# A change to a kernel

A Trainium2 kernel in raw Bass. Each change is traced through the code before it is run; then its result is given, and at the end why.

## The inputs

From the reference program:

~~~python
kernel_name = 'mk_xattn_seq_d2_seqx_r8_2ecdf2'
~~~

The reference program's inputs, by name, type and shape:

~~~text
x: float32 [64, 128, 128]
ctx_1024: float32 [64, 77, 128]
mask_Bx1xSxS2_ff0: float32 [64, 1, 128, 77]
mask_1x1xSxS2_ff0: float32 [1, 1, 128, 77]
mask_1xSxS2_bk1: bool [1, 128, 77]
L0_xattn_ln1_w: float32 [128]
L0_xattn_ln2_w: float32 [128]
L0_xattn_Wq: float32 [128, 1024]
L0_xattn_Wk: float32 [128, 256]
L0_xattn_Wv: float32 [128, 256]
L0_xattn_Wo: float32 [1024, 128]
L0_xattn_Wgate: float32 [128, 512]
L0_xattn_Wup: float32 [128, 512]
L0_xattn_Wdown: float32 [512, 128]
L1_xattn_position_encoding: float32 [1, 512, 128]
L1_xattn_content_bias: float32 [16, 64]
L1_xattn_position_bias: float32 [16, 64]
L1_xattn_segment_encoding: float32 [2, 16, 64]
L1_xattn_segment_bias: float32 [16, 64]
L1_xattn_Wq: float32 [128, 16, 64]
L1_xattn_Wk: float32 [128, 16, 64]
L1_xattn_Wv: float32 [128, 16, 64]
L1_xattn_Wr: float32 [128, 16, 64]
L1_xattn_Wo: float32 [128, 16, 64]
L1_xattn_ln1_gamma: float32 [128]
L1_xattn_ln1_beta: float32 [128]
L1_xattn_W1: float32 [128, 512]
L1_xattn_b1: float32 [512]
L1_xattn_W2: float32 [512, 128]
L1_xattn_b2: float32 [128]
L1_xattn_ln2_gamma: float32 [128]
L1_xattn_ln2_beta: float32 [128]
~~~

## The kernel

This version passes the check below. Parts that the changes do not touch are left out, as marked.

~~~python
from contextlib import ExitStack
import concourse.bass as bass
from concourse import mybir
F32 = mybir.dt.float32
U8 = mybir.dt.uint8
ALU = mybir.AluOpType
ACT = mybir.ActivationFunctionType
AX = mybir.AxisListType
B, S, C, H = 64, 128, 77, 128
NH, D = 16, 64
CC = NH // 2
GKV = 4
FF = 512
FC = FF // 128
J = S + C - 1
CW1 = C + 1
VW = D + 1
# ... lines 18 to 23 left out
def at_least(eng, sem, value):
    if isinstance(value, int) and value <= 0:
        return
    eng.wait_ge(sem, value)
def upto_last(count):
    return min(count, B) if isinstance(count, int) else count
# ... lines 30 to 35 left out
def by_pairs(eng, first, end, step):
    with eng.Fori(first // 2, end // 2) as half:
        for k in range(2):
            step(2 * half + (first % 2 + k), (first + k) % 2)
# ... lines 40 to 43 left out
def layer0(nc, d, x1T, ident, ps, halfneg):
    with ExitStack() as ctx:
# ... lines 46 to 53 left out
        wd = sb("wd", [128, FC, H])
# ... lines 55 to 57 left out
        XC = [sb(f"XC{p}", [128, 2, H]) for p in range(2)]
        XT = [sb(f"XT{p}", [128, S]) for p in range(2)]
        CT = [sb(f"CT{p}", [128, C]) for p in range(2)]
# ... lines 61 to 65 left out
        rstd = [sb(f"rstd{p}", [128, 2]) for p in range(2)]
# ... lines 67 to 70 left out
        VA = [sb(f"VA{p}", [C, GKV, VW]) for p in range(2)]
        QA = sb("QA", [128, NH, D])
        QB = sb("QB", [128, NH, D])
        QT = sb("QT", [128, CC, S])
# ... lines 75 to 81 left out
        XP = sb("XP", [128, H])
# ... lines 83 to 90 left out
        HT = sb("HT", [128, FC, S])
# ... lines 92 to 99 left out
        q_parts, q_roped, k_parts, k_roped = sem("q_parts"), sem("q_roped"), sem("k_parts"), sem("k_roped")
        qt_ready, kt_ready, qt_out, kt_out = sem("qt_ready"), sem("kt_ready"), sem("qt_out"), sem("kt_out")
        s_ready, s_masked, s_max, s_centred, p_ready = (sem(n) for n in ("s_ready", "s_masked", "s_max", "s_centred", "p_ready"))
        pt_ready, pt_out, pt_out_v = sem("pt_ready"), sem("pt_out"), sem("pt_out_v")
        pv_ready, sum_inv, a_ready = sem("pv_ready"), sem("sum_inv"), sem("a_ready")
        at_ready, at_out, wo_ready, xp_ready = sem("at_ready"), sem("at_out"), sem("wo_ready"), sem("xp_ready")
        sq2_ready, mean2_ready, rstd2_ready, hn_ready = (sem(n) for n in ("sq2_ready", "mean2_ready", "rstd2_ready", "hn_ready"))
        hnt_ready, hnt_out, gate_ready, up_ready = (sem(n) for n in ("hnt_ready", "hnt_out", "gate_ready", "up_ready"))
        tanh_ready, silu_ready, ht_ready = sem("tanh_ready"), sem("silu_ready"), sem("ht_ready")
        down_ready, x1t_out = sem("down_ready"), sem("x1t_out")
# ... lines 110 to 112 left out
        def _(sp):
            def load(b, p):
# ... lines 115 to 120 left out
                sp.dma_start(XT[p][:, :], d["xT"][b, :, :]).then_inc(x_in[p], 16)
                sp.dma_start(CT[p][:, :], d["ctxT"][:, b, :]).then_inc(x_in[p], 16)
# ... lines 123 to 133 left out
            sp.dma_start(wd[:, :, :], d["wd"]).then_inc(w_in, 16)
# ... lines 135 to 140 left out
            by_pairs(sp, 2, B, both)
        @block.tensor
        def _(pe):
            def project(f, p):
                at_least(pe, x_in[p], 40 * (f - p) + 80)
                at_least(pe, s_masked, 2 * f)
                for k in range(2):
                    mm = nc.tensor.matmul(ps[:, k, :], XT[p][:, :], wq[:, k * 512:(k + 1) * 512], start=True, stop=True)
                mm.then_inc(q_ready, 1)
            def project_kv(f, p):
                at_least(pe, xp_ready, f - 1)
# ... lines 152 to 158 stand in the diff
                for g, bank in enumerate((3, 4, 5, 7)):
                    for n in range(4 * g, 4 * g + 4):
                        mm = nc.tensor.transpose(ps[0:C, bank, (n % 4) * S:(n % 4 + 1) * S], P[:, n, :], ident[:, :])
                    mm.then_inc(pt_ready, 1)
            def transpose_normed(e):
                pe.wait_ge(hn_ready, e + 1)
                nc.tensor.transpose(ps[:, 6, 0:S], HN[:, :], ident[:, :]).then_inc(hnt_ready, 1)
            def gate_up(e):
                pe.wait_ge(hnt_out, e + 1)
                for k in range(FC):
                    mm = nc.tensor.matmul(ps[:, 6, k * S:(k + 1) * S], wgu[:, k * 128:(k + 1) * 128], HNT[:, :],
                                          start=True, stop=True)
                mm.then_inc(gate_ready, 1)
                at_least(pe, pt_out_v, upto_last(e + 2))
                for k in range(FC):
                    mm = nc.tensor.matmul(ps[:, 7, k * S:(k + 1) * S], wgu[:, FF + k * 128:FF + (k + 1) * 128], HNT[:, :],
                                          start=True, stop=True)
                mm.then_inc(up_ready, 1)
            def weigh_values(m, p):
                pe.wait_ge(pt_out, 3 * (m + 1))
                pe.wait_ge(pt_out_v, m + 1)
                for k, (a, z) in enumerate(BANKS):
                    for n in range(a, z):
                        g = n // 4
# ... lines 183 to 210 stand in the diff
                                                  KT[64 * u:64 * u + 64, k, :], start=True, stop=True)
                    mm.then_inc(s_ready, 1)
            def transpose_attn(m):
                pe.wait_ge(a_ready, 3 * (m + 1))
                for k in range(2):
                    for c in range(4 * k, 4 * k + 4):
                        mm = nc.tensor.transpose(ps[:, 3 + k, (c % 4) * S:(c % 4 + 1) * S],
                                                 A[:, c * 128:(c + 1) * 128], ident[:, :])
# ... lines 219 to 227 stand in the diff
                    mm = nc.tensor.matmul(ps[:, 2, 0:H], AT[:, c, :], wo[:, c, :], start=(c == 0), stop=(c == CC - 1))
                mm.then_inc(wo_ready, 1)
            def step(t, p, front=True, mid=True, end=True):
# ... lines 231 to 252 stand in the diff
            pe.wait_ge(w_scaled, 3)
            step(-1, 1, mid=False, end=False)
            step(0, 0, end=False)
            step(1, 1)
            step(2, 0)
            by_pairs(pe, 3, B - 1, step)
# ... lines 259 to 261 left out
        def _(act):
            def kv_evict(f, p):
# ... lines 264 to 267 left out
                nc.scalar.activation(KS[:, :], ps[0:C, 2, 0:GKV * D], ACT.Copy, scale=rstd[p][0:C, 1:2])
                nc.scalar.activation(VA[p][:, :, 0:D], ps[0:C, 2, GKV * D:].rearrange("c (g d) -> c g d", g=GKV),
                                     ACT.Copy, scale=rstd[p][0:C, 1:2]).then_inc(kv_out, 1)
            def probs_evict(m):
                for g, bank in enumerate((3, 4, 5)):
# ... lines 273 to 275 left out
                    nc.scalar.copy(PT[:, 4 * g:4 * g + 4, :], ps[0:C, bank, :].rearrange("c (n q) -> c n q", n=4)).then_inc(pt_out, 1)
            def normed_evict(e):
                act.wait_ge(hnt_ready, e + 1)
                at_least(act, up_ready, e)
                nc.scalar.copy(HNT[:, :], ps[:, 6, 0:S]).then_inc(hnt_out, 1)
            def tanh(e):
# ... lines 282 to 294 stand in the diff
                    nc.scalar.activation(P[:, 8 * k:8 * k + 8, :], P[:, 8 * k:8 * k + 8, :], ACT.Exp).then_inc(p_ready, 1)
            def attn_evict(m):
                at_least(act, wo_ready, m)
                for k in range(2):
                    act.wait_ge(at_ready, 2 * m + k + 1)
# ... lines 300 to 320 stand in the diff
            step(-1, 1, mid=False, end=False)
            step(0, 0, end=False)
            step(1, 1)
            step(2, 0)
            by_pairs(act, 3, B - 1, step)
# ... lines 326 to 328 left out
        def _(dve):
            def mean_squares(f, p):
                at_least(dve, x_in[p], 40 * (f - p) + 80)
                at_least(dve, summed, f)
                nc.vector.tensor_tensor(sq[:, :, :], XC[p][:, :, :], XC[p][:, :, :], ALU.mult).then_inc(squared, 1)
                dve.wait_ge(squared, f + 1)
                nc.vector.tensor_reduce(ss[:, :], sq[:, :, :], AX.X, ALU.add).then_inc(summed, 1)
                dve.wait_ge(summed, f + 1)
                at_least(dve, rstd_ready, f)
                nc.vector.tensor_scalar(ms[:, :], ss[:, :], 1.0 / H, EPS0, ALU.mult, ALU.add).then_inc(mean_ready, 1)
            def scaled_rope(f, p):
                dve.wait_ge(rstd_ready, f + 1)
                at_least(dve, q_parts, f)
                nc.vector.tensor_scalar(rope_s[:, :], rope_q[:, :], rstd[p][:, 0:1], None, ALU.mult).then_inc(rope_s_ready, 1)
            def rope(f):
# ... lines 344 to 350 left out
                nc.vector.tensor_tensor(QB[:, :, D // 2:], q[:, :, 0:D // 2], bcast_mid(rope_s[:, D + D // 2:], NH),
                                        ALU.mult).then_inc(q_parts, 1)
            def probs_evict(m):
                dve.wait_ge(pt_ready, 4 * (m + 1))
                at_least(dve, pv_ready, m)
                nc.vector.tensor_copy(PT[:, 12:16, :], ps[0:C, 7, :].rearrange("c (n q) -> c n q", n=4)).then_inc(pt_out_v, 1)
            def silu(e):
                dve.wait_ge(tanh_ready, e + 1)
                at_least(dve, ht_ready, e)
                nc.vector.scalar_tensor_tensor(SG[:, :], TH[:, :], 1.0, ps[:, 6, :], ALU.add, ALU.mult).then_inc(silu_ready, 1)
                dve.wait_ge(silu_ready, e + 1)
                dve.wait_ge(up_ready, e + 1)
                at_least(dve, down_ready, e)
                nc.vector.tensor_tensor(HT[:, :, :].rearrange("p k q -> p (k q)"), SG[:, :], ps[:, 7, :], ALU.mult).then_inc(ht_ready, 1)
            def normalise(m):
                dve.wait_ge(pv_ready, m + 1)
                at_least(dve, a_ready, 3 * m)
                for k, (a, z) in enumerate(BANKS):
                    o = ps[:, 3 + k, 0:(z - a) * VW].rearrange("p (n d) -> p n d", d=VW)
                    nc.vector.reciprocal(RS[:, a:z].unsqueeze(2), o[:, :, D:VW]).then_inc(sum_inv, 1)
                at_least(dve, at_ready, 2 * m)
                for k, (a, z) in enumerate(BANKS):
                    o = ps[:, 3 + k, 0:(z - a) * VW].rearrange("p (n d) -> p n d", d=VW)
                    dve.wait_ge(sum_inv, 3 * m + k + 1)
                    nc.vector.tensor_tensor(A[:, a * D:z * D].rearrange("p (n d) -> p n d", d=D), o[:, :, 0:D],
                                            bcast_last(RS[:, a:z], D), ALU.mult).then_inc(a_ready, 1)
            def mask_max(f, p):
                at_least(dve, pt_ready, 4 * f)
                at_least(dve, s_centred, 2 * f)
                for k in range(2):
                    dve.wait_ge(s_ready, 2 * f + k + 1)
# ... lines 382 to 384 left out
                    nc.vector.tensor_tensor(P[:, 8 * k:8 * k + 8, :].rearrange("p (k n) c -> p k n c", k=2), sc, mk,
                                            ALU.add).then_inc(s_masked, 1)
                for k in range(2):
                    dve.wait_ge(s_masked, 2 * f + k + 1)
                    nc.vector.tensor_reduce(MX[:, 8 * k:8 * k + 8], P[:, 8 * k:8 * k + 8, :], AX.X, ALU.max).then_inc(s_max, 1)
            def residual_norm(m, p):
# ... lines 391 to 393 left out
                nc.vector.tensor_tensor(XP[:, :], ps[:, 2, 0:H], XR[p][:, :], ALU.add).then_inc(xp_ready, 1)
                dve.wait_ge(xp_ready, m + 1)
                nc.vector.tensor_tensor(sq2[:, :], XP[:, :], XP[:, :], ALU.mult).then_inc(sq2_ready, 1)
                dve.wait_ge(sq2_ready, 2 * m + 1)
                nc.vector.tensor_reduce(ss2[:, :], sq2[:, :], AX.X, ALU.add).then_inc(sq2_ready, 1)
# ... lines 399 to 403 left out
            def step(t, p, front=True, mid=True, end=True, more=True):
                if front:
                    rope(t + 1)
                if mid:
                    probs_evict(t)
                if end:
                    silu(t - 1)
                if mid:
                    normalise(t)
                if front:
                    mask_max(t + 1, 1 - p)
                    if more:
                        mean_squares(t + 2, p)
                if mid:
                    residual_norm(t, p)
                if front and more:
                    scaled_rope(t + 2, p)
            for p in range(2):
                last = nc.vector.memset(XC[p][:, :, :], 0.0)
            last.then_inc(pads, 1)
            for p in range(2):
                last = nc.vector.memset(VA[p][:, :, :], 1.0)
# ... lines 426 to 475 left out
            def step(t, p, front=True, mid=True, more=True):
                if front:
                    rope_keys(t + 1)
                    rope_sum(t + 1)
                    centre(t + 1)
                    if more:
                        rstd_x(t + 2, p)
                if mid:
                    rstd_mlp(t)
# ... lines 485 to 494 left out
def prepare1(nc, d, t, ident, ones, ps):
    MT, GM, WT, U, DW, DC, ctxT = t["MT"], t["GM"], t["WT"], t["U"], t["DW"], t["DC"], t["ctxT"]
# ... lines 497 to 633 left out
def position_terms(nc, t, bd, x1T, ps):
    GM, WT, U = t["GM"], t["WT"], t["U"]
    with ExitStack() as ctx:
# ... lines 637 to 643 left out
        stored = [sem(f"stored{p}") for p in range(2)]
# ... lines 645 to 650 left out
        def _(act):
            def step(k, p):
                at_least(act, g_ready, 3 * (k - 1))
                nc.scalar.copy(xq[p][:, :, :], x1T[:, :, bass.ds(2 * k, 2)].rearrange("p b s -> p s b")).then_inc(xq_ready, 1)
            loop(act, step)
        @block.tensor
        def _(pe):
            def step(k, p):
                pe.wait_ge(xq_ready, k + 1)
                at_least(pe, w_added, 3 * (k - 1))
                for g, (a, z) in enumerate(BANKS):
                    nc.tensor.matmul(ps[:, 3 * p + g, 0:(z - a) * CW1], xq[p][:, :, :].rearrange("p s b -> p (s b)"),
                                     GM[:, a:z, bass.ds(S - 2 - 2 * k, CW1)], start=True, stop=True).then_inc(g_ready, 1)
            loop(pe, step)
        @block.vector
        def _(dve):
            def step(k, p):
                at_least(dve, stored[p], 16 * (k - p))
                for g, (a, z) in enumerate(BANKS):
                    dve.wait_ge(g_ready, 3 * k + g + 1)
                    nc.vector.tensor_tensor(ev[p][:, a:z, :], ps[:, 3 * p + g, 0:(z - a) * CW1].rearrange("p (n c) -> p n c", c=CW1),
                                            WT[:, a:z, bass.ds(S - 2 - 2 * k, CW1)], ALU.add).then_inc(w_added, 1)
            loop(dve, step)
        @block.gpsimd
        def _(pool):
            def step(k, p):
                pool.wait_ge(w_added, 3 * k + 3)
                nc.gpsimd.tensor_tensor(ev[p][:, :, :], ev[p][:, :, :], U[:, :, :], ALU.add).then_inc(u_added, 1)
            loop(pool, step)
        @block.sync
        def _(sp):
            def step(k, p):
                dma_after(sp, u_added, k + 1)
                for s in range(2):
                    sp.dma_start(bd[:, 2 * k + s, :], ev[p][64 * s:64 * s + 64, :, :].rearrange("b n c -> b (n c)")).then_inc(stored[p], 16)
            loop(sp, step)
            for p in range(2):
                sp.wait_ge(stored[p], 32 * (S // 4))
def layer1(nc, d, t, bd, out, x1T, ident, ps, halfneg):
    MT, DW, DC, ctxT = t["MT"], t["DW"], t["DC"], t["ctxT"]
    with ExitStack() as ctx:
# ... lines 692 to 695 left out
        wv = sb("wv", [128, NH * D])
# ... lines 697 to 700 left out
        rows = sb("rows", [128, 5, H])
# ... lines 702 to 704 left out
        XT = [sb(f"XT{p}", [128, S]) for p in range(2)]
        CT = [sb(f"CT{p}", [128, C]) for p in range(2)]
        BD = [sb(f"BD{p}", [128, NH, CW1]) for p in range(2)]
        DS = sb("DS", [128, NH])
        T = sb("T", [128, NH, C])
        Z = sb("Z", [128, NH, 2, C])
        X1 = [sb(f"X1{p}", [128, H]) for p in range(2)]
        VA = [sb(f"VA{p}", [C, NH, VW]) for p in range(2)]
# ... lines 713 to 717 left out
        AT = sb("AT", [128, CC, S])
        Y = sb("Y", [128, 2, H])
        st = sb("st", [128, 2, 6])
        mv = sb("mv", [128, 2, 2])
        ve = sb("ve", [128, 2])
        rs = sb("rs", [128, 2])
        NRM = sb("NRM", [128, 2, H])
        Z1 = sb("Z1", [128, H])
        ZB = sb("ZB", [128, H])
        ZT = sb("ZT", [128, S])
        HT = sb("HT", [128, FC, S])
        OUT = [sb(f"OUT{p}", [128, H]) for p in range(2)]
        w_in, pads = sem("w_in"), sem("pads")
        bd_in = [sem(f"bd_in{p}") for p in range(2)]
# ... lines 732 to 739 stand in the diff
        @block.sync
        def _(sp):
            def load(b, p):
# ... lines 743 to 749 left out
            for tile, n in ((wv, "wv1"), (w1, "w1"), (b1, "b1"), (seg8, "seg"), (nm, "cmask")):
# ... lines 751 to 753 left out
            sp.dma_start(rows[:, :, :], d["rows"].partition_broadcast(128)).then_inc(w_in, 16)
            def step(b, p):
                load(b, p)
                store(b - 2, p)
            def store(b, p):
                dma_after(sp, e["out_ready"], b + 1)
                sp.dma_start(out[b, :, :], OUT[p][:, :]).then_inc(stored[p], 16)
            by_pairs(sp, 2, B, step)
            store(B - 2, 0)
            store(B - 1, 1)
            for p in range(2):
# ... lines 765 to 775 stand in the diff
                for k in range(3):
                    if part == 1:
                        pe.wait_ge(e["z_out"], 3 * f + k + 1)
# ... lines 779 to 782 left out
                                              ctxT[:, bass.ds(f, 2), :].rearrange("p b c -> p (b c)"), start=True, stop=True)
                    mm.then_inc(e["z_ready"], 1)
            def transpose_probs(m):
# ... lines 786 to 792 stand in the diff
                        mm = nc.tensor.transpose(ps[0:C, bank, (n % 4) * S:(n % 4 + 1) * S], P[:, n, :], ident[:, :])
                    mm.then_inc(e["pt_ready"], 1)
            def transpose_normed(b):
                pe.wait_ge(e["z1_ready"], b + 1)
                nc.tensor.transpose(ps[:, 6, 0:S], Z1[:, :], ident[:, :]).then_inc(e["zt_ready"], 1)
            def up(b):
                pe.wait_ge(e["zt_out"], b + 1)
                for k in range(FC):
                    mm = nc.tensor.matmul(ps[:, 6, k * S:(k + 1) * S], w1[:, k * 128:(k + 1) * 128], ZT[:, :], start=True, stop=True)
                mm.then_inc(e["h_ready"], 1)
            def weigh_values(m, p):
                pe.wait_ge(e["pt_out"], 3 * (m + 1))
                pe.wait_ge(e["pt_out_v"], m + 1)
                for k, (a, z) in enumerate(BANKS):
                    for n in range(a, z):
                        mm = nc.tensor.matmul(ps[:, 3 + k, (n - a) * VW:(n - a + 1) * VW], PT[:, n, :], VA[p][:, n, :],
# ... lines 809 to 821 stand in the diff
                    pe.wait_ge(e["z_out"], 3 * f + 6)
                else:
                    pe.wait_ge(e["s_added"], 3 * f)
                for k, (a, z) in enumerate(BANKS):
                    nc.tensor.matmul(ps[:, k, 0:(z - a) * C], XT[p][:, :], Z[:, a:z, p, :],
                                     start=True, stop=True).then_inc(e["s_ready"], 1)
            def transpose_attn(m):
                pe.wait_ge(e["a_ready"], 3 * (m + 1))
                for k in range(2):
                    for c in range(4 * k, 4 * k + 4):
                        mm = nc.tensor.transpose(ps[:, 3 + k, (c % 4) * S:(c % 4 + 1) * S], A[:, c * 128:(c + 1) * 128], ident[:, :])
                    mm.then_inc(e["at_ready"], 1)
            def down(b):
                pe.wait_ge(e["ht_out"], b + 1)
                for k in range(FC):
                    mm = nc.tensor.matmul(ps[:, 5, 0:H], HT[:, k, :], w2[:, k, :], start=(k == 0), stop=(k == FC - 1))
# ... lines 838 to 850 stand in the diff
                    transpose_probs(t)
                if front and p == 1:
                    fold_context(t + 1, 1)
                if end:
                    transpose_normed(t - 1)
                    up(t - 1)
# ... lines 857 to 864 stand in the diff
                    down(t - 1)
# ... lines 866 to 876 stand in the diff
        def _(act):
            def fetch(f, p):
                at_least(act, e["s_ready"], 3 * (f - 1))
                nc.scalar.copy(XT[p][:, :], x1T[:, f, :])
                nc.scalar.copy(CT[p][:, :], ctxT[:, f, :]).then_inc(e["xt_ready"], 1)
            def fold_evict(f, part):
                if part == 0:
                    at_least(act, e["s_ready"], 3 * f)
                for k in range(3 * part, 3 * part + 3):
                    a, z = Z_HEADS[k]
                    act.wait_ge(e["z_ready"], 3 * f + k + 1)
                    nc.scalar.copy(Z[:, a:z, :, :].rearrange("p n b c -> p (n b c)"), ps[:, k % 3, 0:(z - a) * 2 * C]) \
                        .then_inc(e["z_out"], 1)
            def probs_evict(m):
                for g, bank in enumerate((3, 4, 5)):
# ... lines 892 to 894 left out
                    nc.scalar.copy(PT[:, 4 * g:4 * g + 4, :], ps[0:C, bank, :].rearrange("c (n q) -> c n q", n=4)).then_inc(e["pt_out"], 1)
            def normed_evict(b):
                act.wait_ge(e["zt_ready"], b + 1)
                at_least(act, e["h_ready"], b)
                nc.scalar.copy(ZT[:, :], ps[:, 6, 0:S]).then_inc(e["zt_out"], 1)
            def relu(b):
                act.wait_ge(e["h_ready"], b + 1)
                at_least(act, e["down_ready"], b)
                for k in range(FC):
                    last = nc.scalar.activation(HT[:, k, :], ps[:, 6, k * S:(k + 1) * S], ACT.Relu, bias=b1[:, k:k + 1])
                last.then_inc(e["ht_out"], 1)
            def values_evict(f, p):
# ... lines 907 to 913 stand in the diff
                    nc.scalar.activation(P[:, a:z, :], P[:, a:z, :], ACT.Exp).then_inc(e["p_ready"], 1)
            def attn_evict(m):
                at_least(act, e["wo_ready"], m)
                for k in range(2):
# ... lines 918 to 925 stand in the diff
                    fold_evict(t + 1, 1)
# ... lines 927 to 939 stand in the diff
            fetch(0, 0)
            step(-1, 1, mid=False, end=False)
            step(0, 0, end=False)
            step(1, 1)
            step(2, 0)
            by_pairs(act, 3, B - 3, step)
            step(B - 3, 1)
            step(B - 2, 0, more=False)
            step(B - 1, 1, front=False)
# ... lines 949 to 960 stand in the diff
                nc.vector.tensor_copy(PT[:, 12:16, :], ps[0:C, 7, :].rearrange("c (n q) -> c n q", n=4)).then_inc(e["pt_out_v"], 1)
            def normalise(m):
                dve.wait_ge(e["pv_ready"], m + 1)
                at_least(dve, e["a_ready"], 3 * m)
                for k, (a, z) in enumerate(BANKS):
                    o = ps[:, 3 + k, 0:(z - a) * VW].rearrange("p (n d) -> p n d", d=VW)
                    nc.vector.reciprocal(RS[:, a:z].unsqueeze(2), o[:, :, D:VW]).then_inc(e["sum_inv"], 1)
                at_least(dve, e["at_ready"], 2 * m)
                for k, (a, z) in enumerate(BANKS):
                    o = ps[:, 3 + k, 0:(z - a) * VW].rearrange("p (n d) -> p n d", d=VW)
                    dve.wait_ge(e["sum_inv"], 3 * m + k + 1)
                    nc.vector.tensor_tensor(A[:, a * D:z * D].rearrange("p (n d) -> p n d", d=D), o[:, :, 0:D],
                                            bcast_last(RS[:, a:z], D), ALU.mult).then_inc(e["a_ready"], 1)
            def add_max(f):
# ... lines 975 to 977 left out
                for k, (a, z) in enumerate(BANKS):
                    dve.wait_ge(e["s_ready"], 3 * f + k + 1)
                    nc.vector.tensor_tensor(P[:, a:z, :], ps[:, k, 0:(z - a) * C].rearrange("p (n c) -> p n c", c=C),
                                            T[:, a:z, :], ALU.add).then_inc(e["s_added"], 1)
                for k, (a, z) in enumerate(BANKS):
                    dve.wait_ge(e["s_added"], 3 * f + k + 1)
                    nc.vector.tensor_reduce(MX[:, a:z], P[:, a:z, :], AX.X, ALU.max).then_inc(e["s_max"], 1)
# ... lines 985 to 991 stand in the diff
                nc.vector.bn_stats(st[:, k, :], Y[:, k, :]).then_inc(stat, 1)
                dve.wait_ge(stat, 2 * b + 1)
                dve.nop(nofuse=True)
# ... lines 995 to 1037 stand in the diff
        def _(pool):
            def terms(f, p):
                pool.wait_ge(e["ds_ready"], f + 1)
                at_least(pool, e["s_added"], 3 * f)
                nc.gpsimd.tensor_tensor(T[:, :, :], bcast_mid(seg[:, :], NH), bcast_last(DS[:, :], C), ALU.mult).then_inc(e["t_seg"], 1)
                pool.wait_ge(e["t_seg"], f + 1)
                nc.gpsimd.tensor_tensor(T[:, :, :], T[:, :, :], bcast_mid(nm[:, :], NH), ALU.add).then_inc(e["t_mask"], 1)
# ... lines 1045 to 1085 stand in the diff
            return ctx.enter_context(nc.sbuf_tensor(name, shape, dt))
        ps = ctx.enter_context(nc.psum_tensor("ps", [128, 8, BANK], F32))
        bd = nc.dram_tensor("bd_scratch", [B, S, NH * CW1], F32, kind="Internal").ap()
        ident = sb("ident", [128, 128])
        ones = sb("ones", [128, 128])
        halfneg = sb("halfneg", [128, 2])
        x1T = sb("x1T", [128, B, S])
        c_in = ctx.enter_context(nc.semaphore("c_in"))
        with nc.Block() as block:
            @block.sync
            def _(sp):
                sp.dma_start(ident[:, :], d["ident"]).then_inc(c_in, 16)
# ... lines 1098 to 1104 left out
        with nc.sbuf_tensor("GM", [128, NH, J], F32) as GM, nc.sbuf_tensor("WT", [128, NH, J], F32) as WT, \
                nc.sbuf_tensor("U", [128, NH, CW1], F32) as U:
# ... lines 1107 to 1162 left out
~~~

## The check

Each version is built for the chip and then run in the instruction-level simulator with its race detector on. The run must end, and the outputs must be finite and agree with the reference within bounds. A version can fail by a data race, a semaphore race, a deadlock, NaN or inf, wrong values, a read of memory that it has not written, or a refusal by the build. The simulator fills memory that was never written with NaN and refuses most reads of bytes that still belong to an earlier tile.

## Change 1, to the kernel above

~~~diff
--- before.py
+++ after.py
@@ -152,7 +152,6 @@
                 nc.tensor.matmul(ps[0:C, 2, :], CT[p][:, :], wkv[:, :], start=True, stop=True).then_inc(kv_ready, 1)
             def transpose_probs(m):
                 at_least(pe, at_out, 2 * m)
-                at_least(pe, x1t_out, m - 1)
                 at_least(pe, a_ready, 3 * m)
                 at_least(pe, s_masked, 2 * (m + 1))
                 pe.wait_ge(p_ready, 2 * (m + 1))
@@ -183,28 +182,31 @@
                         mm = nc.tensor.matmul(ps[:, 3 + k, (n - a) * VW:(n - a + 1) * VW], PT[:, n, :], VA[p][:, g, :],
                                               start=True, stop=True)
                 mm.then_inc(pv_ready, 1)
-            def transpose_qk(f):
-                at_least(pe, silu_ready, f - 1)
-                at_least(pe, ht_ready, f - 1)
-                if isinstance(f, int) and f < 2:
-                    at_least(pe, pt_out_v, f)
-                    at_least(pe, xp_ready, f - 1)
-                pe.wait_ge(q_roped, f + 1)
-                for k in range(2):
-                    for c in range(4 * k, 4 * k + 4):
-                        mm = nc.tensor.transpose(ps[:, 6 + k, (c % 4) * S:(c % 4 + 1) * S],
-                                                 QA[:, 2 * c:2 * c + 2, :].rearrange("q u d -> q (u d)"), ident[:, :])
-                    mm.then_inc(qt_ready, 1)
+            def transpose_k(f):
                 pe.wait_ge(kv_out, f + 1)
                 pe.wait_ge(k_roped, f + 1)
                 for a in range(2):
                     mm = nc.tensor.transpose(ps[:, 2, a * C:(a + 1) * C], KA[:, a * 128:(a + 1) * 128], ident[0:C, 0:C])
                 mm.then_inc(kt_ready, 1)
+            def transpose_q(f, k):
+                if k == 0:
+                    at_least(pe, silu_ready, f - 1)
+                    if isinstance(f, int) and f < 2:
+                        at_least(pe, s_masked, 2 * f)
+                        at_least(pe, pt_out_v, f)
+                    pe.wait_ge(q_roped, f + 1)
+                else:
+                    at_least(pe, ht_ready, f - 1)
+                for c in range(4 * k, 4 * k + 4):
+                    mm = nc.tensor.transpose(ps[:, 6 + k, (c % 4) * S:(c % 4 + 1) * S],
+                                             QA[:, 2 * c:2 * c + 2, :].rearrange("q u d -> q (u d)"), ident[:, :])
+                mm.then_inc(qt_ready, 1)
             def scores(f):
-                pe.wait_ge(qt_out, 2 * (f + 1))
                 pe.wait_ge(kt_out, f + 1)
                 pe.wait_ge(q_parts, f + 1)
+                at_least(pe, x1t_out, f - 1)
                 for k in range(2):
+                    pe.wait_ge(qt_out, 2 * f + k + 1)
                     for i in range(4):
                         for u in range(2):
                             mm = nc.tensor.matmul(ps[:, S_BANKS[2 * k + u], i * C:(i + 1) * C], QT[64 * u:64 * u + 64, 4 * k + i, :],
@@ -219,9 +221,11 @@
                     mm.then_inc(at_ready, 1)
             def down(e):
                 pe.wait_ge(ht_ready, e + 1)
+                at_least(pe, q_parts, upto_last(e + 3))
+                at_least(pe, s_masked, 2 * upto_last(e + 2))
                 for k in range(FC):
-                    nc.tensor.matmul(ps[:, 5, 0:S], wd[:, k, :], HT[:, k, :], start=(k == 0), stop=False)
-                nc.tensor.matmul(ps[:, 5, 0:S], XP[:, :], ident[:, :], start=False, stop=True).then_inc(down_ready, 1)
+                    nc.tensor.matmul(ps[:, 0, 0:S], wd[:, k, :], HT[:, k, :], start=(k == 0), stop=False)
+                nc.tensor.matmul(ps[:, 0, 0:S], XP[:, :], ident[:, :], start=False, stop=True).then_inc(down_ready, 1)
             def project_out(m):
                 pe.wait_ge(at_out, 2 * (m + 1))
                 for c in range(CC):
@@ -231,22 +235,24 @@
                 if front:
                     project(t + 1, 1 - p)
                     project_kv(t + 1, 1 - p)
+                if end:
+                    transpose_normed(t - 1)
                 if mid:
                     transpose_probs(t)
                 if end:
-                    transpose_normed(t - 1)
                     gate_up(t - 1)
                 if mid:
                     weigh_values(t, p)
                 if front:
-                    transpose_qk(t + 1)
+                    transpose_k(t + 1)
+                    transpose_q(t + 1, 0)
+                if end:
+                    down(t - 1)
+                if front:
+                    transpose_q(t + 1, 1)
                     scores(t + 1)
                 if mid:
                     transpose_attn(t)
-                if end:
-                    if mid:
-                        pe.wait_ge(a_ready, 3 * (t + 1))
-                    down(t - 1)
                 if mid:
                     project_out(t)
             pe.wait_ge(w_in, 16 * NW)
@@ -282,13 +288,13 @@
                 act.wait_ge(gate_ready, e + 1)
                 at_least(act, silu_ready, e)
                 nc.scalar.activation(TH[:, :], ps[:, 6, :], ACT.Tanh, scale=0.5).then_inc(tanh_ready, 1)
-            def qk_evict(f):
+            def k_evict(f):
                 at_least(act, s_ready, 2 * f)
-                for k in range(2):
-                    act.wait_ge(qt_ready, 2 * f + k + 1)
-                    nc.scalar.copy(QT[:, 4 * k:4 * k + 4, :], ps[:, 6 + k, :].rearrange("c (n q) -> c n q", n=4)).then_inc(qt_out, 1)
                 act.wait_ge(kt_ready, f + 1)
                 nc.scalar.copy(KT[:, :, :], ps[:, 2, 0:2 * C].rearrange("p (a c) -> p a c", a=2)).then_inc(kt_out, 1)
+            def q_evict(f, k):
+                act.wait_ge(qt_ready, 2 * f + k + 1)
+                nc.scalar.copy(QT[:, 4 * k:4 * k + 4, :], ps[:, 6 + k, :].rearrange("c (n q) -> c n q", n=4)).then_inc(qt_out, 1)
             def exps(f):
                 for k in range(2):
                     act.wait_ge(s_centred, 2 * f + k + 1)
@@ -300,21 +306,25 @@
                     nc.scalar.copy(AT[:, 4 * k:4 * k + 4, :], ps[:, 3 + k, :].rearrange("c (n q) -> c n q", n=4)).then_inc(at_out, 1)
             def x1_evict(e):
                 act.wait_ge(down_ready, e + 1)
-                nc.scalar.copy(x1T[:, e, :], ps[:, 5, 0:S]).then_inc(x1t_out, 1)
+                nc.scalar.copy(x1T[:, e, :], ps[:, 0, 0:S]).then_inc(x1t_out, 1)
             def step(t, p, front=True, mid=True, end=True):
                 if front:
                     kv_evict(t + 1, 1 - p)
+                if end:
+                    normed_evict(t - 1)
                 if mid:
                     probs_evict(t)
                 if end:
-                    normed_evict(t - 1)
                     tanh(t - 1)
                 if front:
-                    qk_evict(t + 1)
-                if mid:
-                    attn_evict(t)
+                    k_evict(t + 1)
+                    q_evict(t + 1, 0)
                 if end:
                     x1_evict(t - 1)
+                if front:
+                    q_evict(t + 1, 1)
+                if mid:
+                    attn_evict(t)
                 if front:
                     exps(t + 1)
             act.wait_ge(pads, 2)
@@ -732,8 +742,8 @@
         stored = [sem(f"stored{p}") for p in range(2)]
         names = ("seg_ready xt_ready dd_ready ds_ready t_seg t_mask t_ready z_ready z_out v_ready v_out s_ready s_added s_max "
                  "s_centred p_ready pt_ready pt_out pt_out_v pv_ready sum_inv a_ready at_ready at_out wo_ready "
-                 "y_ready stat1 var1 rstd1 nrm1 gam1 z1_ready zb_ready zt_ready zt_out h_ready ht_out down_ready "
-                 "w_ready stat2 var2 rstd2 nrm2 gam2 out_ready").split()
+                 "y_ready stat1 var1 rstd1 nrm1 z1_ready zb_ready zt_ready zt_out h_ready ht_out down_ready "
+                 "w_ready stat2 var2 rstd2 nrm2 out_ready").split()
         e = {n: sem(n) for n in names}
         NW = 8
         block = ctx.enter_context(nc.Block())
@@ -765,11 +775,15 @@
                 sp.wait_ge(stored[p], 16 * (B // 2))
         @block.tensor
         def _(pe):
-            def front1(f, p):
-                pe.wait_ge(e["xt_ready"], f + 1)
-                at_least(pe, e["v_out"], 2 * f)
-                nc.tensor.matmul(ps[:, 7, 0:NH], XT[p][:, :], DW[:, :], start=True, stop=True)
-                nc.tensor.transpose(ps[:, 7, 128:256], XT[p][:, :], ident[:, :]).then_inc(e["dd_ready"], 1)
+            def rows_and_segments(f, p, rows_of=True, more=True):
+                if rows_of:
+                    at_least(pe, e["pt_out_v"], f)
+                    at_least(pe, e["v_out"], 2 * f + 2)
+                    mm = nc.tensor.transpose(ps[:, 7, 128:256], XT[p][:, :], ident[:, :])
+                if more:
+                    pe.wait_ge(e["xt_ready"], f + 2)
+                    mm = nc.tensor.matmul(ps[:, 7, 0:NH], XT[1 - p][:, :], DW[:, :], start=True, stop=True)
+                mm.then_inc(e["dd_ready"], 1)
             def fold_context(f, part):
                 if part == 0:
                     at_least(pe, e["s_added"], 3 * f)
@@ -786,7 +800,7 @@
                 at_least(pe, e["at_out"], 2 * m)
                 at_least(pe, e["a_ready"], 3 * m)
                 at_least(pe, e["w_ready"], m - 1)
-                pe.wait_ge(e["ds_ready"], upto_last(m + 2))
+                pe.wait_ge(e["v_out"], 2 * upto_last(m + 2))
                 pe.wait_ge(e["p_ready"], 3 * (m + 1))
                 for g, bank in enumerate((3, 4, 5, 7)):
                     for n in range(4 * g, 4 * g + 4):
@@ -809,13 +823,11 @@
                                               start=True, stop=True)
                 mm.then_inc(e["pv_ready"], 1)
             def values(f, p):
-                at_least(pe, e["ht_out"], f - 1)
-                at_least(pe, e["pt_out_v"], f)
-                if isinstance(f, int):
-                    pe.wait_ge(e["ds_ready"], f + 1)
-                    at_least(pe, e["y_ready"], f - 1)
-                for k in range(2):
-                    nc.tensor.matmul(ps[0:C, 6 + k, :], CT[p][:, :], wv[:, k * 512:(k + 1) * 512], start=True, stop=True) \
+                at_least(pe, e["w_ready"], f - 2)
+                at_least(pe, e["a_ready"], 3 * (f - 1))
+                pe.wait_ge(e["ds_ready"], f + 1)
+                for k, bank in enumerate((5, 7)):
+                    nc.tensor.matmul(ps[0:C, bank, :], CT[p][:, :], wv[:, k * 512:(k + 1) * 512], start=True, stop=True) \
                         .then_inc(e["v_ready"], 1)
             def scores(f, p):
                 if p == 0:
@@ -838,13 +850,12 @@
                 mm.then_inc(e["down_ready"], 1)
             def project_out(m, p):
                 pe.wait_ge(e["at_out"], 2 * (m + 1))
-                pe.wait_ge(e["v_out"], 2 * upto_last(m + 2))
                 for c in range(CC):
                     mm = nc.tensor.matmul(ps[:, 6, 0:H], AT[:, c, :], wo[:, c, :], start=(c == 0), stop=(c == CC - 1))
                 mm.then_inc(e["wo_ready"], 1)
-            def step(t, p, front=True, mid=True, end=True):
-                if front:
-                    front1(t + 1, 1 - p)
+            def step(t, p, front=True, mid=True, end=True, more=True):
+                if front:
+                    values(t + 1, 1 - p)
                     if p == 1:
                         fold_context(t + 1, 0)
                 if mid:
@@ -857,8 +868,8 @@
                 if mid:
                     weigh_values(t, p)
                 if front:
-                    values(t + 1, 1 - p)
                     scores(t + 1, 1 - p)
+                    rows_and_segments(t + 1, 1 - p, more=more)
                 if mid:
                     transpose_attn(t)
                 if end:
@@ -866,11 +877,14 @@
                 if mid:
                     project_out(t, p)
             pe.wait_ge(w_in, 16 * NW)
+            rows_and_segments(-1, 1, rows_of=False)
             step(-1, 1, mid=False, end=False)
             step(0, 0, end=False)
             step(1, 1)
             step(2, 0)
-            by_pairs(pe, 3, B - 1, step)
+            by_pairs(pe, 3, B - 3, step)
+            step(B - 3, 1)
+            step(B - 2, 0, more=False)
             step(B - 1, 1, front=False)
             step(B, 0, front=False, mid=False)
         @block.scalar
@@ -907,7 +921,7 @@
                 at_least(act, e["pv_ready"], f - 1)
                 for k in range(2):
                     act.wait_ge(e["v_ready"], 2 * f + k + 1)
-                    nc.scalar.copy(VA[p][:, 8 * k:8 * k + 8, 0:D], ps[0:C, 6 + k, :].rearrange("c (n d) -> c n d", d=D)).then_inc(e["v_out"], 1)
+                    nc.scalar.copy(VA[p][:, 8 * k:8 * k + 8, 0:D], ps[0:C, 5 + 2 * k, :].rearrange("c (n d) -> c n d", d=D)).then_inc(e["v_out"], 1)
             def exps(f):
                 for k, (a, z) in enumerate(BANKS):
                     act.wait_ge(e["s_centred"], 3 * f + k + 1)
@@ -918,8 +932,12 @@
                     act.wait_ge(e["at_ready"], 2 * m + k + 1)
                     nc.scalar.copy(AT[:, 4 * k:4 * k + 4, :], ps[:, 3 + k, :].rearrange("c (n q) -> c n q", n=4)).then_inc(e["at_out"], 1)
             def step(t, p, front=True, mid=True, end=True, more=True):
-                if front and p == 1:
-                    fold_evict(t + 1, 0)
+                if front and more:
+                    fetch(t + 2, p)
+                if front:
+                    values_evict(t + 1, 1 - p)
+                    if p == 1:
+                        fold_evict(t + 1, 0)
                 if mid:
                     probs_evict(t)
                 if front and p == 1:
@@ -927,13 +945,9 @@
                 if end:
                     normed_evict(t - 1)
                     relu(t - 1)
-                if front:
-                    values_evict(t + 1, 1 - p)
                 if mid:
                     attn_evict(t)
                 if front:
-                    if more:
-                        fetch(t + 2, p)
                     exps(t + 1)
             act.wait_ge(pads, 1)
             act.wait_ge(w_in, 16 * NW)
@@ -949,12 +963,15 @@
             step(B, 0, front=False, mid=False)
         @block.vector
         def _(dve):
-            def segment_diff(f, p):
-                dve.wait_ge(e["dd_ready"], f + 1)
-                at_least(dve, e["t_seg"], f)
-                nc.vector.tensor_tensor(DS[:, :], ps[:, 7, 0:NH], DC[:, :], ALU.add)
-                at_least(dve, e["y_ready"], f - 1)
-                nc.vector.tensor_copy(X1[p][:, :], ps[:, 7, 128:256]).then_inc(e["ds_ready"], 1)
+            def rows_and_segments(f, p, rows_of=True, more=True):
+                dve.wait_ge(e["dd_ready"], f + 2)
+                if more:
+                    at_least(dve, e["t_seg"], f + 1)
+                    last = nc.vector.tensor_tensor(DS[:, :], ps[:, 7, 0:NH], DC[:, :], ALU.add)
+                if rows_of:
+                    at_least(dve, e["y_ready"], f - 1)
+                    last = nc.vector.tensor_copy(X1[p][:, :], ps[:, 7, 128:256])
+                last.then_inc(e["ds_ready"], 1)
             def probs_evict(m):
                 dve.wait_ge(e["pt_ready"], 4 * (m + 1))
                 at_least(dve, e["pv_ready"], m)
@@ -985,7 +1002,7 @@
                     dve.wait_ge(e["s_max"], 3 * f + k + 1)
                     nc.vector.tensor_tensor(P[:, a:z, :], P[:, a:z, :], bcast_last(MX[:, a:z], C), ALU.subtract) \
                         .then_inc(e["s_centred"], 1)
-            def layer_norm(k, b, source_ready):
+            def layer_norm(k, b, source_ready, outp, done, scale_row, shift_row):
                 stat, var, rstd, nrm = (e[n + str(k + 1)] for n in ("stat", "var", "rstd", "nrm"))
                 dve.wait_ge(source_ready, b + 1)
                 at_least(dve, stat, 2 * b)
@@ -995,43 +1012,49 @@
                 nc.vector.bn_aggr(mv[:, k, :], st[:, k, :]).then_inc(stat, 1)
                 dve.wait_ge(stat, 2 * b + 2)
                 nc.vector.tensor_scalar(ve[:, k:k + 1], mv[:, k, 1:2], EPS1, None, ALU.add).then_inc(var, 1)
+                nc.vector.scalar_tensor_tensor(NRM[:, k, :], Y[:, k, :], mv[:, k, 0:1], rows[:, scale_row, :],
+                                               ALU.subtract, ALU.mult).then_inc(nrm, 1)
+                dve.wait_ge(nrm, b + 1)
                 dve.wait_ge(rstd, b + 1)
-                at_least(dve, e["gam" + str(k + 1)], b)
-                nc.vector.tensor_scalar(NRM[:, k, :], Y[:, k, :], mv[:, k, 0:1], rs[:, k:k + 1], ALU.subtract, ALU.mult).then_inc(nrm, 1)
+                nc.vector.scalar_tensor_tensor(outp, NRM[:, k, :], rs[:, k:k + 1], rows[:, shift_row, :],
+                                               ALU.mult, ALU.add).then_inc(done, 1)
             def norm1(m, p):
                 dve.wait_ge(e["wo_ready"], m + 1)
-                at_least(dve, e["nrm1"], m)
                 nc.vector.tensor_tensor(Y[:, 0, :], ps[:, 6, 0:H], X1[p][:, :], ALU.add).then_inc(e["y_ready"], 1)
-                layer_norm(0, m, e["y_ready"])
-            def norm2(b):
+                at_least(dve, e["zt_ready"], m)
+                at_least(dve, e["zb_ready"], m)
+                layer_norm(0, m, e["y_ready"], Z1[:, :], e["z1_ready"], 0, 1)
+            def norm2(b, p):
                 dve.wait_ge(e["down_ready"], b + 1)
                 dve.wait_ge(e["zb_ready"], b + 1)
-                at_least(dve, e["nrm2"], b)
                 nc.vector.tensor_tensor(Y[:, 1, :], ps[:, 5, 0:H], ZB[:, :], ALU.add).then_inc(e["w_ready"], 1)
-                layer_norm(1, b, e["w_ready"])
-            def step(t, p, front=True, mid=True, end=True):
-                if front:
-                    segment_diff(t + 1, 1 - p)
+                at_least(dve, stored[p], 8 * (b - p))
+                layer_norm(1, b, e["w_ready"], OUT[p][:, :], e["out_ready"], 3, 4)
+            def step(t, p, front=True, mid=True, end=True, more=True):
                 if mid:
                     probs_evict(t)
                     normalise(t)
                 if front:
                     add_max(t + 1)
+                    rows_and_segments(t + 1, 1 - p, more=more)
+                if mid:
+                    norm1(t, p)
                 if end:
-                    norm2(t - 1)
-                if mid:
-                    norm1(t, p)
+                    norm2(t - 1, 1 - p)
             for p in range(2):
                 last = nc.vector.memset(VA[p][:, :, :], 1.0)
             last.then_inc(pads, 1)
             dve.wait_ge(w_in, 16 * NW)
             nc.vector.tensor_copy(seg[:, :], seg8[:, :])
             nc.vector.tensor_scalar(nm[:, :], nm[:, :], -1e30, None, ALU.mult).then_inc(e["seg_ready"], 1)
+            rows_and_segments(-1, 1, rows_of=False)
             step(-1, 1, mid=False, end=False)
             step(0, 0, end=False)
             step(1, 1)
             step(2, 0)
-            by_pairs(dve, 3, B - 1, step)
+            by_pairs(dve, 3, B - 3, step)
+            step(B - 3, 1)
+            step(B - 2, 0, more=False)
             step(B - 1, 1, front=False)
             step(B, 0, front=False, mid=False)
         @block.gpsimd
@@ -1045,41 +1068,32 @@
                 pool.wait_ge(e["t_mask"], f + 1)
                 at_least(pool, bd_in[p], 16 * (f - p) + 32)
                 nc.gpsimd.tensor_tensor(T[:, :, :], T[:, :, :], BD[p][:, :, 0:C], ALU.add).then_inc(e["t_ready"], 1)
-            def weigh_norm(k, b, scale_row, shift_row, outp, done):
-                var, rstd, nrm, gam = (e[n + str(k + 1)] for n in ("var", "rstd", "nrm", "gam"))
-                pool.wait_ge(var, b + 1)
-                at_least(pool, nrm, b)
-                nc.gpsimd.tensor_tensor(rs[:, k:k + 1], ve[:, k:k + 1], halfneg[:, 0:1], ALU.pow).then_inc(rstd, 1)
-                pool.wait_ge(nrm, b + 1)
-                nc.gpsimd.tensor_tensor(NRM[:, k, :], NRM[:, k, :], rows[:, scale_row, :], ALU.mult).then_inc(gam, 1)
-                pool.wait_ge(gam, b + 1)
-                nc.gpsimd.tensor_tensor(outp, NRM[:, k, :], rows[:, shift_row, :], ALU.add).then_inc(done, 1)
+            def rstd(k, b):
+                pool.wait_ge(e[f"var{k + 1}"], b + 1)
+                nc.gpsimd.tensor_tensor(rs[:, k:k + 1], ve[:, k:k + 1], halfneg[:, 0:1], ALU.pow).then_inc(e[f"rstd{k + 1}"], 1)
             def norm1(m):
-                at_least(pool, e["zt_ready"], m)
-                at_least(pool, e["zb_ready"], m)
-                weigh_norm(0, m, 0, 1, Z1[:, :], e["z1_ready"])
+                rstd(0, m)
                 pool.wait_ge(e["z1_ready"], m + 1)
-                at_least(pool, e["w_ready"], m)
                 nc.gpsimd.tensor_tensor(ZB[:, :], Z1[:, :], rows[:, 2, :], ALU.add).then_inc(e["zb_ready"], 1)
-            def norm2(b, p):
-                at_least(pool, stored[p], 8 * (b - p))
-                weigh_norm(1, b, 3, 4, OUT[p][:, :], e["out_ready"])
-            def step(t, p, front=True, mid=True, end=True):
-                if front:
-                    terms(t + 1, 1 - p)
+            def step(t, p, mid=True, end=True, more=True):
+                if mid:
+                    norm1(t)
                 if end:
-                    norm2(t - 1, 1 - p)
-                if mid:
-                    norm1(t)
+                    rstd(1, t - 1)
+                if more:
+                    terms(t + 2, p)
             pool.wait_ge(w_in, 16 * NW)
             pool.wait_ge(e["seg_ready"], 1)
+            terms(0, 0)
             step(-1, 1, mid=False, end=False)
             step(0, 0, end=False)
             step(1, 1)
             step(2, 0)
-            by_pairs(pool, 3, B - 1, step)
-            step(B - 1, 1, front=False)
-            step(B, 0, front=False, mid=False)
+            by_pairs(pool, 3, B - 3, step)
+            step(B - 3, 1)
+            step(B - 2, 0, more=False)
+            step(B - 1, 1, more=False)
+            step(B, 0, mid=False, more=False)
 def build(nc, d, out):
     with ExitStack() as ctx:
         def sb(name, shape, dt=F32):
~~~

### Trace

1. The diff, hunk by hunk.
 - Layer 0 PE: `transpose_probs` loses `x1t_out`. `transpose_qk` becomes `transpose_k` (bank 2) and `transpose_q` (banks 6, 7).
 - `scores` gains `x1t_out` and waits `qt_out` by halves. `down` moves from bank 5 to bank 0 with `q_parts` and `s_masked` waits. The PE step is reordered.
 - Layer 0 ACT: `k_evict`, `q_evict`, `x1_evict` from bank 0, reordered.
 - Layer 1 names: `gam1`, `gam2` go.
 - Layer 1 PE: `front1` becomes `rows_and_segments`, placed after `scores`. `values` moves from banks 6, 7 to 5, 7 and to the step's head. `transpose_probs` waits `v_out`, and `project_out` loses its `v_out` wait.
 - Layer 1 ACT: `fetch(t + 2, p)` and `values_evict` move to the step's head.
 - Layer 1 DVE: the last multiply and add of the norm move here (NRM, Z1, OUT). `norm1(t)` now precedes `norm2(t - 1)`.
 - Layer 1 Pool: `weigh_norm` shrinks to `rstd`. `norm1` keeps the ZB write and drops `at_least(pool, e["w_ready"], m)`. `terms` runs one batch further ahead, at the step's end.

2. Bank 0 in layer 0: can `down(e)` hit q of `project(t+1)` while `rope(t+1)` reads it? With e=t-1, `at_least(pe, q_parts, upto_last(e + 3))` asks t+2, which is the end of `rope(t+1)`. `s_masked` 2(t+1) is the end of `mask_max(t)`. At t=1 the values are 3 and 4; at t=62, 64 and 126; at t=64 both clamp, to 64 and 128. Then `scores(t+1)` waits `x1t_out` t, so `x1_evict(t-1)` has left bank 0. The final `down(63)` lacks an `x1t_out` wait, but `gate_up(63)` waited `hnt_out` 64. That copy follows `x1_evict(62)` on ACT, whose queue is strict FIFO. Bank 0 is ordered.

3. Banks 3 to 7 in layer 0. Without `down`, bank 5 has PV as its previous user, covered by `at_least(pe, a_ready, 3 * m)`. `transpose_normed(t-1)` now precedes the `s_masked` wait in `transpose_probs`. In steps with a front, `project(t+1)` has already waited `s_masked` 2(t+1). `transpose_q(f, 0)` waits `silu_ready` f-1 for bank 6. `transpose_q(f, 1)` waits `ht_ready` f-1 for bank 7, and at f=1 `pt_out_v` 1 was taken in half 0. `S_BANKS` is defined in left-out lines, so whether half 0 of `scores` touches bank 7 before its eviction cannot be read here.

4. Can layer 0 deadlock? PE order is k, q half 0, down, q half 1, scores. ACT order is k, q half 0, x1, q half 1, attn. These agree. `down(t-1)` needs `silu(t-1)`, which needs `tanh(t-1)` and `up_ready` t, both issued earlier in the step. No cycle shows in the printed lines.

5. Layer 1 bank 7 and bank 5. The call `rows_and_segments(f)` brings `dd_ready` and `ds_ready` to f+2, because the opening call with f=-1 gives 1. `values(t+1)` waits `ds_ready` t+2, so DVE has read call t out of bank 7. For bank 5 it waits `w_ready` t-1 (norm2 of t-2) and `a_ready` 3t (PV of t-1). `transpose_probs(t)` waits `v_out` 2(t+2), clamped to 128. The banks hold up.

6. XT: `rows_and_segments(t, p)` transposes `XT[p]` after `scores(t)`, while `fetch(t+2)` waits only `s_ready` 3(t+1), given by `scores(t)` itself. Does anything else order them? For t≥1, ACT ran `attn_evict(t-1)` in the previous step, waiting `at_ready` 2t. Those transposes follow on PE, and the Trainium skill's TensorE page says MATMULs complete in program order. That closes it for t≥1.

7. For t=0, step -1 has `mid=False`, so there is no `attn_evict`. ACT runs `exps(0)` on `s_centred` 3, then `fetch(2, 0)` on `s_ready` 3. `s_centred` comes from DVE's max and centring, ahead of DVE's own `dd_ready` 2 wait. The PE read of `XT[0]` by `nc.tensor.transpose(ps[:, 7, 128:256], XT[p][:, :], ...)` increments only `dd_ready`, which ACT never waits on. Thus the write to `XT[0]` is unordered against that read. In time the transpose very likely ends first, but no semaphore says so.

8. Layer 1 norms. Are the new DVE operands ordered? `mv` is read after `stat` 2b+2. NRM is read after `nrm` b+1, `rs` after `rstd` b+1. `rs` is rewritten by Pool only after `var` b+1, which is later than the previous DVE read. All operands are SBUF fp32 with `[P,1]` scalars, which DVE may take. Z1 is guarded by `zt_ready` m and `zb_ready` m. OUT is guarded by `stored[p]` 8(b-p), which for b=2 is 16, one store. These close.

9. ZB: who writes and who reads? Pool `norm1(m)` waits `z1_ready` m+1 and writes ZB, increment `zb_ready`. DVE `norm2(b)` waits `down_ready` b+1 and `zb_ready` b+1, then reads ZB into `Y[:, 1, :]`, increment `w_ready`. The deleted `at_least(pool, e["w_ready"], m)` held Pool until norm2(m-1) had read. Does the new order replace it?

10. Run t=1. DVE issues `norm1(1, 1)` first: it waits `zb_ready` 1 and ends by raising `z1_ready` to 2. Only then does it issue `norm2(0, 0)`, which reads ZB of batch 0. Pool step 1 runs `norm1(1)`: `rstd(0, 1)`, then `z1_ready` ≥ 2, then writes ZB for batch 1. After `z1_ready` 2 the Pool write and DVE read both run free. DVE's `zb_ready` ≥ 1 is already met, and a minimum wait does not exclude the value 2.

11. Can `down_ready` order them? `down(0)` follows `ht_out` 1 and does not depend on Pool's write of batch 1, and ahead of that write Pool waits on nothing from norm2(0). At t=30, norm1(30) raises `z1_ready` to 31, Pool writes ZB(30), and norm2(29) reads ZB. At t=63 the same holds for norm2(62). Only norm2(63), at t=64, has no rival write. If Pool wins, norm2(t-1) adds the residual of the wrong batch, giving finite wrong values as the consequence.

12. The remaining counts. `terms(t+2)` waits `ds_ready` t+3 and `s_added` 3(t+2), both from DVE step t before `norm1`, so no cycle with Pool's `norm1(t)` ahead of it. `by_pairs(…, 3, B - 3)` covers 3 to 60, followed by 61, 62, 63, 64. No `gam` name is left in use.

13. Weighing: the ZB write against the read in `norm2(t - 1)` is unordered in 63 of 64 batches, with the guarding wait gone and the DVE order turned round. The `XT[0]` case at the start is a second, narrower unordered pair. Both are memory accesses that nothing orders, and wrong values would only follow from them. The forecast is a data race in layer 1.

Verdict before the run: it fails with a data race (chance of passing: 3 in 100).

### Result

The version failed with a data race.

~~~text
RaceCondition: Single-core race (core 0)
WRITE(l1_XT0) without proper synchronization with prior op READ(l1_XT0) which is PE instruction #6285, but this WRITE is only synchronized with PE instructions through #6284.
Prior Instruction I-2875 :  PE Matmult wait:S[l1_v_out]>=2 out=[dt.float32@ps_set+3712:[[4096, 128], [1, 128]]] in=[dt.float32@ident_set:[[128, 128], [1, 128]], dt.float32@l1_XT0_set:[[128, 128], [1, 128]]] start_tensor_calc=True stop_tensor_calc=True is_transpose=True tile_size=(128, 128) tile_position=(0, 0) 
Current Instruction I-3661 : ACT TensorCopy wait:S[l1_s_ready]>=3 out=[dt.float32@l1_XT0_set:[[128, 128], [1, 128]]] in=[dt.float32@x1T_set+256:[[8192, 128], [1, 128]]] 
~~~

## Trying a fix

Step 7: ACT write I-3661 waits `l1_s_ready` 3, ordering it through PE #6284, but PE transpose I-2875, the read #6285, raises only `dd_ready`. `fetch(f)` needs `dd_ready` f, the end of call f-2. Steps 9 to 11 name the ZB race; the deleted `w_ready` wait returns.

~~~diff
--- before.py
+++ after.py
@@ -892,4 +892,5 @@
             def fetch(f, p):
                 at_least(act, e["s_ready"], 3 * (f - 1))
+                at_least(act, e["dd_ready"], f)
                 nc.scalar.copy(XT[p][:, :], x1T[:, f, :])
                 nc.scalar.copy(CT[p][:, :], ctxT[:, f, :]).then_inc(e["xt_ready"], 1)
@@ -1075,4 +1076,5 @@
                 rstd(0, m)
                 pool.wait_ge(e["z1_ready"], m + 1)
+                at_least(pool, e["w_ready"], m)
                 nc.gpsimd.tensor_tensor(ZB[:, :], Z1[:, :], rows[:, 2, :], ALU.add).then_inc(e["zb_ready"], 1)
             def step(t, p, mid=True, end=True, more=True):
~~~

`fetch(t + 2)` now follows PE call t, issued in step t-1, whose needs come from `fetch(t + 1)`, `values_evict(t)` and `probs_evict(t - 1)`, so no cycle appears. Pool's ZB write now follows `norm2(t - 1)`'s read, which needs only `zb_ready` t from the step before, and DVE reaches it after raising `z1_ready`. The remaining risk is a further unordered pair or wait in the left-out lines. A pass is likely. Chance of passing: 84 in 100.

The patched version failed with a data race.

~~~text
PsumBankConflict: PSUM bank conflict (core 0): PE WRITE(ps) and the earlier DVE READ(ps) both use PSUM bank 5, partitions 0-31, and nothing orders them: the earlier instruction is DVE instruction #3795 and engine PE is only synchronized with DVE instructions through #3794. Two engines may not access one 2048-byte PSUM bank within the same 32-partition quadrant at the same time, reads included and whether or not their bytes overlap (here partitions 0-127 on DVE and 0-127 on PE): the bank is one single-ported RAM per partition and the hardware does not arbitrate. On trn2 the NEFF runs to completion and NRT reports TRAINIUM_NC_ERROR_TYPE_PSUM_COLLISION (NRT_EXEC_COMPLETED_WITH_ERR, code 1004), a colliding read can return corrupted data and a colliding Activation or DVE write is mostly dropped; measured for every pairing of a PE write, an Activation read or write and a DVE read or write in one block, clean across quadrants and across banks. Order the two with a semaphore wait, or put them on different banks. (neuron-cc's scheduler fences such pairs, in a pass concourse does not run; Tile
~~~

### A second try, on top of the first

The first faults are gone and one they hid shows. PE's write of bank 5 is ordered only through DVE #3794; #3795 is the read. The message is cut and names neither batch nor code line. Recounted, `down(63)` in step 64 fits: step 64 has no front or mid, so its `z1_ready` 64 and `ht_out` 64 reach DVE only through `norm1(63)`. Change 1 put `norm1(t)` before `norm2(t - 1)`, so the next DVE instruction, `norm2(62)`'s add from bank 5, follows that count. Earlier steps are covered by the `w_ready` m-1 wait in `transpose_probs`, equal to b for `down(b)`. The repair must supply `w_ready` b; inside `down` it serves every step and keeps the new DVE order.

~~~diff
--- before.py
+++ after.py
@@ -846,4 +846,5 @@
             def down(b):
                 pe.wait_ge(e["ht_out"], b + 1)
+                at_least(pe, e["w_ready"], b)
                 for k in range(FC):
                     mm = nc.tensor.matmul(ps[:, 5, 0:H], HT[:, k, :], w2[:, k, :], start=(k == 0), stop=(k == FC - 1))
~~~

`norm2(b - 1)` raises `w_ready` to b after its bank 5 read, so `down(b)` cannot write before it. That read needs `down_ready` b and `zb_ready` b, both from before `down(b)`, so no cycle arises; b=0 needs no wait. In steps 1 to 63 the count was already awaited, so only step 64 gains an order. Little remains after `down(63)` that could hide another fault. A pass is very likely. Chance of passing: 93 in 100.

The patched version passed the check.

The pass bears out the bank 5 reading, and the patch cures all three faults. ZB was never reported, so its line is not proven by itself; the patched version was not run on a chip. `fetch(1, 1)` now waits `dd_ready` 1 without need. For f of 2 and more, the `s_ready` wait in `fetch(f)` is now redundant, because PE raises `dd_ready` f after `scores(f - 2)`. "raises only `dd_ready`" is false: in call 0 the matmul behind the transpose increments. "needs only `zb_ready` t" omits `down_ready` t.

## Why change 1 failed

The rule for `XT[0]`, from the first message and the code: a rewrite needs an order after the last reader, here a wait that covers it. Before the change `front1` did this transpose ahead of `scores`, so `s_ready` covered it.

The rule for bank 5, from the second message and the PSUM page of the Trainium skill: a TensorE write and a VectorE read of one bank and quadrant need an order, whatever their bytes. The old DVE order protected it: `norm2(t - 1)` came before `norm1(t)`, so `z1_ready` 64 implied that bank 5 had been read.

On a chip. The Trainium skill's overview calls unsynchronised access by two engines a real hazard, so a chip is exposed. In time the transpose, whose waits are already met, likely wins, because ACT first passes `exps(0)`, which waits on DVE. Not run.

The trace in hindsight. Step 7 found the first reported pair. Step 13 ranked it below ZB, though the checker reported `XT[0]` first.

Step 5, "The banks hold up", is false for bank 5: it checked `values` and `transpose_probs`, but not `down(63)`, whose step has neither.

Step 7, "increments only `dd_ready`", is false: in call 0 the transpose has no increment; the matmul behind it carries it.

The ZB race of steps 9 to 11 follows from the code, in 63 batches, but no run reported it. The patched version restores `w_ready` m. `S_BANKS` in step 3 rested on left-out lines; the pass settles it for the checker only.

To carry over. When a read moves behind the instruction whose semaphore frees its buffer, recheck the refill's wait, above all in prologue steps where a skipped part supplied the order. When two calls on one engine swap, recheck each buffer and bank that their old order protected, through the last trip.
